# A change to a kernel

A Trainium2 kernel in raw Bass. Each change is traced through the code before it is run; then its result is given, and at the end why.

## The inputs

From the reference program:

~~~python
kernel_name = 'mk_perceiver_d1_seqx_r8_c4ef7a'
~~~

The reference program's inputs, by name, type and shape:

~~~text
x: float32 [32, 64, 128]
ctx_1024: float32 [32, 128, 128]
mask_SxS2_ik0: int32 [64, 128]
L0_xattn_Wq: float32 [128, 128]
L0_xattn_bq: float32 [128]
L0_xattn_Wk: float32 [128, 128]
L0_xattn_bk: float32 [128]
L0_xattn_Wv: float32 [128, 128]
L0_xattn_bv: float32 [128]
L0_xattn_Wo: float32 [128, 128]
L0_xattn_bo: float32 [128]
L0_attn_A: float32 [32]
L0_attn_Wb: float32 [128, 32]
L0_attn_bb: float32 [32]
L0_attn_Wc: float32 [32, 128]
L0_attn_bc: float32 [128]
L0_attn_Wd: float32 [128, 128]
L0_attn_bd: float32 [128]
L0_attn_Wdelta: float32 [128, 32]
L0_attn_bdelta: float32 [32]
L0_ffn_routers: float32 [4, 128, 16]
L0_ffn_W1: float32 [16, 128, 512]
L0_ffn_W2: float32 [16, 512, 128]
~~~

## The kernel

This version passes the check below. Parts that the changes do not touch are left out, as marked.

~~~python
from contextlib import ExitStack
import concourse.bass as bass
from concourse import mybir
P = 128
F32 = mybir.dt.float32
BF16 = mybir.dt.bfloat16
I32 = mybir.dt.int32
ACT = mybir.ActivationFunctionType
ALU = mybir.AluOpType
AX = mybir.AxisListType.X
EPS = 1e-5
MASKED = -1e30
# ... lines 13 to 15 left out
def perceiver_block(nc, x, ctx, mask, Wq, bq, Wk, bk, Wv, bv, Wo, bo, A, Wb, bb, Wc, bc, Wd, bd,
                    Wdelta, bdelta, routers, W1, W2, out):
    B, S, D = x.shape
    T = ctx.shape[1]
    HD = D // HEADS
    H = A.shape[0]
    L, _, E = routers.shape
    FF = W1.shape[2]
    N = B * S
    NT = N // P
    BT = P // S
    NG = P // H
    GT = NT // NG
    GW = GT * P
    PIECES = NT + E - 1
    PC = 32
    FC = FF // P
# ... lines 33 to 39 stand in the diff
    ROW = 132
    OLD, GATE, ID = D, D + 1, D + 2
    region = nc.dram_tensor("expert_rows", (E * N, ROW), F32, kind="Internal").ap()
    token_rows = nc.dram_tensor("token_rows", (N, ROW), F32, kind="Internal").ap()
# ... lines 44 to 47 left out
    with ExitStack() as stack:
# ... lines 49 to 52 left out
        banks = [stack.enter_context(nc.psum_tensor(f"bank{i}", [P, 512], F32)) for i in range(8)]
        wq, wk, wv, wo, wd = (sb(n, [P, D]) for n in ("wq", "wk", "wv", "wo", "wd"))
        wdl, wb = sb("wdl", [D, H]), sb("wb", [D, H])
        wc_own = sb("wc_own", [P, NG, D])
# ... lines 57 to 63 left out
        ident = sb("ident", [P, P])
        ones = sb("ones", [P, P])
# ... lines 66 to 75 left out
        iota_r = sb("iota_r", [P, P])
        iota_j = sb("iota_j", [P, PC])
        iota_e1 = sb("iota_e1", [1, E])
        region_at = sb("region_at", [P, E])
        region_part = sb("region_part", [P, E], BF16)
        sorted_pos = sb("sorted_pos", [P, NT])
        not_first = sb("not_first", [P, GW])
        not_first16 = sb("not_first16", [P, 256])
        xs = sb("xs", [P, NT, D])
        cur = sb("cur", [P, NT, D])
        curT = sb("curT", [P, N])
# ... lines 87 to 98 left out
        vm = sb("vm", [P, 3, BT * 4, 160])
# ... lines 100 to 105 left out
        decay = sb("decay", [P, GW // S, S + 1])
        ex, eq, nth, rk = (sb(n, [P, 256]) for n in ("ex", "eq", "nth", "rk"))
        ohb = sb("ohb", [P, 256], BF16)
        nmx, mx, sm, place, hop, counts, ends, shift = (
            sb(n, [P, 16]) for n in ("nmx", "mx", "sm", "place", "hop", "counts", "ends", "shift"))
        place_i, source_i, token_i = (sb(n, [P, NT], I32) for n in ("place_i", "source_i", "token_i"))
        expert_at, piece_at = (sb(n, [P, NT]) for n in ("expert_at", "piece_at"))
        xin = sb("xin", [P, NT, ROW])
# ... lines 114 to 118 left out
        vals = sb("vals", [P, NT, 2], BF16)
        oht = sb("oht", [P, NT, NT], BF16)
        carried = sb("carried", [P, NT, 2, NT], BF16)
# ... lines 122 to 128 left out
        pcmp = sb("pcmp", [1, PC, E - 1])
        pexp, pexp_tile = sb("pexp", [1, PC]), sb("pexp_tile", [1, PC])
        piece_expert = sb("piece_expert", [1, PC], I32)
        piece_tile = sb("piece_tile", [1, PC], I32)
# ... lines 133 to 145 stand in the diff
        s = dict(zip(names, [sem(n) for n in names]))
        ctx_loaded = [sem(f"ctx_loaded{u}") for u in range(2)]
# ... lines 148 to 154 left out
        later_weights = [
            (wdl[:], Wdelta), (wb[:], Wb), (wd[:], Wd), (rt[:], routers.rearrange("l d e -> d l e")),
            (bcr[:], bc.partition_broadcast(P)), (bdr[:], bd.partition_broadcast(P))]
        later_weights += [(dst[g * H:(g + 1) * H, :], src) for g in range(NG)
                          for dst, src in ((wc_own[:, g, :], Wc), (bdl4, col(bdelta)), (bb4, col(bb)),
# ... lines 160 to 172 stand in the diff
            return banks[2] if b == len(PARTS) - 1 else banks[5]
        def logits_bank(r, b):
            return banks[(4, 6)[b % 2] if r == 0 else (1, 4)[b % 2]]
        def experts(a, z):
            return slice(a * E, z * E)
# ... lines 178 to 193 left out
        def _(sp):
            sp.dma_start(xs[:, 0:FIRST, :], x_t[:, 0:FIRST, :]).then_inc(s["x_first_loaded"], 16)
            def load_ctx(t, u, first, last):
                if t >= 2:
                    wait_alone(sp, s["tr_done"], t - 1)
                sp.dma_start(cx[:, u, :, :], ctx_t[:, ds(t * BT, BT), :]).then_inc(ctx_loaded[u], 16)
            def clear_region(e):
                sp.dma_start(region[e * N:(e + 1) * N, :].rearrange("(p k n) d -> p k (n d)", p=P, k=4),
                             zero_rows[:].unsqueeze(1).broadcast_to([P, 4, 4 * ROW])) \
                    .then_inc(s["region_cleared"], 16)
            load_ctx(0, 0, True, False)
            for dst, src in attention_weights:
# ... lines 206 to 227 stand in the diff
        @block.gpsimd
# ... lines 229 to 271 stand in the diff
                    for r in range(4):
                        pool.wait_ge(scored[r], t - 1)
                for b in range(BT):
                    last = g.tensor_tensor(
                        qm[:, u, b, :, :], qT[:, u, b * S:(b + 1) * S].unsqueeze(1).broadcast_to([P, 4, S]),
                        own_head[:].unsqueeze(2).broadcast_to([P, 4, S]), ALU.mult)
# ... lines 278 to 280 left out
            def xln_tile(t, u):
                if t >= 2:
                    pool.wait_ge(s["tr_done"], t - 1)
                g.tensor_scalar(xln[:, u, :], tile_of(t), mean[:, ds(t, 1)], rstd[:, ds(t, 1)],
                                ALU.subtract, ALU.mult).then_inc(s["xln_ready"], 1)
            def add_out_bias(t):
                pool.wait_ge(s["xln_ready"], t + 1)
                g.tensor_tensor(tile_of(t), tile_of(t), bor[:], ALU.add).then_inc(s["xo_ready"], 1)
# ... lines 289 to 296 left out
            xln_tile(1, 1)
            xln_tile(2, 0)
# ... lines 299 to 310 stand in the diff
            wait_normalised(pool, 0, 2)
            wait_normalised(pool, 0, 3)
            g.tensor_tensor(xs[:], xs[:], bcr[:].unsqueeze(1).broadcast_to([P, NT, D]), ALU.add) \
                .then_inc(s["xb_ready"], 1)
            g.memset(yrows[1][:, :, D:ROW], 1.0).then_inc(s["yrow_consts"], 1)
            pool.wait_ge(s["yrow_consts"], 1)
            g.tensor_copy(yrows[1][:, :, ID], sorted_pos[:]).then_inc(s["ids_ready"], 1)
            pool.wait_ge(s["ids_ready"], 1)
            def scatter_rows(r):
# ... lines 320 to 325 stand in the diff
                            in_=yrows[(r + 1) % 2][:, t, :], in_offset=None).then_inc(s["scattered"], 16)
            def gather_rows(layer):
                for t in range(NT):
                    if t == 0 and layer == 0:
                        pool.wait_ge(s["source_ready"], 1)
                        pool.wait_ge(s["rows_stored"], 16)
                    elif t == 0:
                        pool.wait_ge(s["source_ready"], 2 * layer)
                        pool.wait_ge(s["scattered"], layer * 16 * NT)
                    elif t >= 4:
                        if t == 4 and layer > 0:
                            pool.wait_ge(s["source_ready"], 2 * layer + 1)
                        pool.wait_ge(s["xT_mm"], layer * NT + t - 3)
# ... lines 339 to 350 left out
            def finish_rows():
                for t in range(NT):
                    pool.wait_ge(gathered[t], L * 16)
                g.tensor_copy(token_i[:], xin[:, :, ID]).then_inc(s["token_ready"], 1)
                pool.wait_ge(s["token_ready"], 1)
                pool.wait_ge(s["x2_stored"], 16)
                for t in range(ADDED, NT):
                    pool.wait_ge(s["y_ready"], (L - 1) * PIECES + t)
# ... lines 359 to 362 left out
                for t in range(ADDED):
                    pool.wait_ge(s["out_row"], t + 1)
                    g.indirect_dma_start(
                        out=out_rows, out_offset=bass.IndirectOffsetOnAxis(ap=token_i[:, t:t + 1], axis=0),
                        in_=yrows[0][:, t, 0:D], in_offset=None, compute_op=ALU.add).then_inc(s["out_scattered"], 16)
                for t in range(ADDED, NT):
                    pool.wait_ge(s["out_row"], t + 1)
                    g.indirect_dma_start(
# ... lines 371 to 376 stand in the diff
                    carry_ids(layer)
                    if layer == 0:
# ... lines 379 to 383 left out
        def _(act):
            a = nc.scalar
            def std_of(n, tiles):
                act.wait_ge(s["stats_ready"], n)
                a.activation(rstd[:, tiles], rstd[:, tiles], ACT.Sqrt).then_inc(s["sqrt_ready"], 1)
            def normalise_odd_quarters(nth, into):
                act.wait_ge(s["offset_ready"], nth + 1)
                for q in (1, 3):
                    for t in range(4 * q, 4 * q + 4):
                        last = a.activation(into[:, t, 0:D], xs[:, t, :], ACT.Identity, bias=offset[:, t:t + 1],
                                            scale=rstd[:, t:t + 1])
                    last.then_inc(s["ln_odd"], 1)
            step = [0]
            std_of(1, slice(0, FIRST))
            act.wait_ge(s["w_loaded"], W_ATT)
            a.mul(bqc[:], bqc[:], float(HD) ** -0.5).then_inc(s["act_step"], 1)
            step[0] += 1
            act.wait_ge(s["act_step"], step[0])
            def evac_qk(t, u):
# ... lines 403 to 409 left out
                a.activation(qT[:, u, :], banks[7][:, 0:P], ACT.Identity, bias=bqc[:, 0:1],
                             scale=float(HD) ** -0.5)
                a.activation(kT[:, u, :], banks[7][:, P:3 * P], ACT.Identity, bias=bkc[:, 0:1],
                             scale=1.0).then_inc(s["qk_evac"], 1)
# ... lines 414 to 422 left out
            def evac_pt(t, r):
# ... lines 424 to 426 left out
                a.copy(ppT[:, r, :], banks[4][:, :]).then_inc(s["pt_evac_act"], 1)
# ... lines 428 to 442 left out
            def evac_tiles():
                for q in (1, 3):
                    act.wait_ge(s["t_done"], q + 1)
                    a.copy(curT[:, q * 512:(q + 1) * 512], banks[q][:, :]).then_inc(s["t_evac"], 1)
# ... lines 447 to 449 left out
            act.wait_ge(s["later_loaded"], W_LATER)
            a.activation(a_tmp[:, 0:1], a4[:], ACT.Abs).then_inc(s["act_step"], 1)
            step[0] += 1
            act.wait_ge(s["act_step"], step[0])
            a.activation(a_tmp[:, 1:2], a_tmp[:, 0:1], ACT.Exp, scale=-1.0)
            act.wait_ge(s["scan_mm"], 1)
            a.activation(sC[:], banks[4][:, :], ACT.Abs, bias=bdl4[:, 0:1]).then_inc(s["scan_abs"], 1)
            act.wait_ge(s["scan_abs"], 1)
            a.activation(sC[:], sC[:], ACT.Exp, scale=-1.0).then_inc(s["act_step"], 1)
            step[0] += 1
            act.wait_ge(s["act_step"], step[0])
            a.activation(sC[:], sC[:], ACT.Ln, bias=1.0)
            a.activation(a_tmp[:, 2:3], a_tmp[:, 1:2], ACT.Ln, bias=1.0).then_inc(s["scan_soft"], 1)
            act.wait_ge(s["scan_cum"], 1)
            a.activation(decay[:, :, 1:S + 1], sD[:].rearrange("p (b t) -> p b t", t=S), ACT.Exp,
# ... lines 465 to 485 stand in the diff
            def evac_yT(layer, t):
                act.wait_ge(s["yT_mm"], layer * NT + t + 1)
                if t >= 2:
                    act.wait_ge(s["logits_done"], (layer + 1) * NT + t - 1)
                a.copy(yT[:, t % 2, :], banks[0][:, 0:P]).then_inc(s["yT_evac"], 1)
            def one_layer(layer):
                routes = layer + 1 < L
                act.wait_ge(s["pieces_ready"], layer + 1)
                def step(i):
                    if i < PIECES:
                        e = entry(piece_expert, i, mybir.EngineType.Activation, E - 1)
                        if i >= 2:
                            act.wait_ge(s["h_mm"], layer * PIECES + (i - 1))
                        a.copy(w1_piece[:, i % 2, :], w1[:, ds(e * FF, FF)]).then_inc(s["w1_staged"], 1)
                    if i < NT:
                        act.wait_ge(s["xT_mm"], layer * NT + (i + 1))
                        a.copy(xT[:, i * P:(i + 1) * P], banks[i % 2][:, 0:P]).then_inc(s["xT_evac"], 1)
                    if 0 <= i - 1 < PIECES:
                        j = i - 1
                        act.wait_ge(s["h_mm"], layer * PIECES + (j + 1))
                        if j >= 2:
                            act.wait_ge(s["h_ready"], layer * PIECES + (j - 1))
                        a.activation(th[:, j % 2, :], banks[2 + j % 2][:, :], ACT.Tanh, scale=0.5) \
                            .then_inc(s["tanh_done"], 1)
                    if routes and 0 <= i - 18 < NT - 1:
                        evac_yT(layer, i - 18)
                    if routes:
                        for b in ending(i - 19):
                            exponentials(layer + 1, b)
                piece_steps(step)
                if routes:
                    evac_yT(layer, NT - 1)
                    exponentials(layer + 1, 4)
            act.wait_ge(s["w1_loaded"], 16 * E)
            for layer in range(L):
                one_layer(layer)
# ... lines 522 to 528 stand in the diff
                if t == 1:
                    pe.wait_ge(s["a_evac"], 1)
                elif t >= 2:
                    pe.wait_ge(s["v_evac"], t - 1)
                nc.tensor.transpose(banks[5][:, 0:P], xln[:, u, :], ident[:])
                nc.tensor.transpose(banks[5][:, P:2 * P], cx[:, u, 0, :], ident[:])
# ... lines 535 to 643 left out
            pe.wait_ge(s["consts_dve"], 2)
# ... lines 645 to 650 left out
            def stay_warm(bank, products):
                for n in range(products):
                    mm(bank[:, :].rearrange("p (k t) -> p k t", k=4), onesb[:],
                       trib[:].unsqueeze(1).broadcast_to([P, 4, P]), start=True, stop=True)
# ... lines 655 to 664 left out
            pe.wait_ge(s["later_loaded"], W_LATER)
            for w, bank in ((wdl, banks[4]), (wb, banks[5])):
                for g in range(NG):
                    last = mm(bank[H * g:H * (g + 1), :], w[:], curT[:, g * GW:(g + 1) * GW],
                              start=True, stop=True)
                last.then_inc(s["scan_mm"], 1)
# ... lines 671 to 677 stand in the diff
                last = mm(banks[k // 4][:, (k % 4) * P:(k % 4 + 1) * P], sC[:, c * P:(c + 1) * P],
                          wc_own[:, g, :], start=False, stop=(k % 4 == 3))
                if k % 4 == 3:
                    last.then_inc(s["scan_out"], 1)
            stay_warm(banks[7], 24)
            pe.wait_ge(s["x2_ready"], 4)
            def ranks_at_once():
# ... lines 685 to 698 stand in the diff
                    last = mm(banks[4][:, 0:2 * NT], ohr[:, k, :],
                              carried[:, k, :, :].rearrange("p v j -> p (v j)"), start=(k == 0), stop=(k == NT - 1))
                last.then_inc(s["inv_done"], 1)
            def ranks(r, b):
                a, z = PARTS[b]
# ... lines 704 to 709 left out
                if b >= 1:
                    pe.wait_ge(s["place_ready"], nth_placed(r, b - 1))
# ... lines 712 to 714 left out
                pe.wait_ge(s["oh_ready"], nth_part(r, b))
                for k in range(a, z):
# ... lines 717 to 719 left out
                    last = mm(blocks(k, k + 1), trib[:], hot, start=False, stop=(k == z - 1))
                last.then_inc(s["rank_done"], 1)
            def logits(r, t, b, rowsT):
                mm(logits_bank(r, b)[:, experts(t, t + 1)], rowsT, rt[:, r, :], start=True, stop=True) \
                    .then_inc(s["logits_done"], 1)
# ... lines 725 to 734 stand in the diff
            invert()
            stay_warm(banks[7], 12)
            pe.wait_ge(s["w2_loaded"], 16 * E)
            def one_layer(layer):
                routes = layer + 1 < L
                r = layer + 1
                pe.wait_ge(s["pieces_ready"], layer + 1)
# ... lines 742 to 745 left out
                def transpose_y(t):
                    pe.wait_ge(s["y_ready"], count(t + E))
                    if t >= 1:
                        pe.wait_ge(s["yT_evac"], layer * NT + t)
                    nc.tensor.transpose(banks[0][:, 0:P], yrows[layer % 2][:, t, 0:D], ident[:]) \
                        .then_inc(s["yT_mm"], 1)
                def logits_y(t):
                    b = part_of(t)
                    pe.wait_ge(s["yT_evac"], layer * NT + t + 1)
                    if b >= 2 and t == PARTS[b][0]:
# ... lines 756 to 762 stand in the diff
                        else:
                            pe.wait_ge(s["scaled"], (layer - 1) * NT + i + 1)
                        if i >= 2:
# ... lines 766 to 771 stand in the diff
                            pe.wait_ge(s["xT_evac"], layer * NT + (j + 1))
                        pe.wait_ge(s["w1_staged"], count(j + 1))
                        if j >= 2:
                            pe.wait_ge(s["h_ready"], count(j - 1))
                        for c in range(FC):
                            last = mm(banks[2 + j % 2][:, c * P:(c + 1) * P],
                                      w1_piece[:, j % 2, c * P:(c + 1) * P], xT[:, ds(tile_of[j] * P, P)],
                                      start=True, stop=True)
# ... lines 780 to 785 stand in the diff
                        j = i - 2
                        e = entry(piece_expert, j, mybir.EngineType.PE, E - 1)
                        pe.wait_ge(s["h_ready"], count(j + 1))
                        if j >= 2:
                            pe.wait_ge(s["y_ready"], count(j - 1))
                        for c in range(FC):
                            last = mm(banks[6 + j % 2][:, 0:D], hh[:, j % 2, c * P:(c + 1) * P],
                                      w2[:, ds(e * FF + c * P, P)], start=(c == 0), stop=(c == FC - 1))
                        last.then_inc(s["y_mm"], 1)
                    if routes and 0 <= i - 18 < NT - 1:
                        logits_y(i - 18)
                    if routes:
                        for b in ending(i - 20):
                            ranks(r, b)
# ... lines 800 to 809 left out
        def _(dve):
            v = nc.vector
            step = [0]
            def link(ins):
                ins.then_inc(s["dve_step"], 1)
                step[0] += 1
                dve.wait_ge(s["dve_step"], step[0])
            def tile_stats(t):
                return v.bn_stats(st[:, ds(t, 1), :].rearrange("p a k -> p (a k)"),
                                  xs[:, ds(t, 1), :].rearrange("p a d -> p (a d)")).then_inc(s["x_stats"], 1)
            def finish_stats(n, done, tiles):
# ... lines 821 to 828 left out
                v.scalar_tensor_tensor(r, gap, 0.25, r, ALU.mult, ALU.add).then_inc(s["stats_ready"], 1)
# ... lines 830 to 840 left out
            def normalise(out, t):
                return v.tensor_scalar(out, xs[:, ds(t, 1), :].rearrange("p a d -> p (a d)"),
                                       mean[:, ds(t, 1)],
                                       rstd[:, ds(t, 1)], ALU.subtract, ALU.mult)
            dve.wait_ge(s["x_first_loaded"], 16)
            for t in range(FIRST):
# ... lines 847 to 853 stand in the diff
                for b in range(BT):
                    v.tensor_copy(bvr2[:, b * D:(b + 1) * D], bvr[:])
                v.tensor_scalar(mask_bias[:], mask_i[:], 0.0, MASKED, ALU.is_equal, ALU.mult)
                link(v.tensor_scalar(keep[:], mask_i[:], 0.0, None, ALU.not_equal))
                v.tensor_reduce(out=keep_any[:], in_=keep[:], axis=AX, op=ALU.max).then_inc(s["consts_dve"], 1)
# ... lines 859 to 866 left out
            def scores_max(t, r, first):
# ... lines 868 to 870 left out
                v.tensor_reduce(out=nmax[:, r, :], in_=banks[r][:, :].rearrange("p (k t) -> p k t", k=4),
                                axis=AX, op=ALU.max, negate=True).then_inc(s["nmax_ready"], 1)
# ... lines 873 to 883 left out
            def attention_out(t, u):
# ... lines 885 to 889 left out
                v.tensor_tensor(attnT[:, u, :], banks[6][:, 0:P], rden[:], ALU.mult).then_inc(s["attn_ready"], 1)
# ... lines 891 to 922 left out
            finish_stats(2, NT, slice(FIRST, NT))
            invert_std(2, slice(FIRST, NT))
            each_tile(tile)
            attention_out(NT - 2, 0)
            residual(NT - 2, 0)
# ... lines 928 to 933 stand in the diff
            normalise_even_quarters(cur)
            for q in (0, 2):
                dve.wait_ge(s["t_done"], q + 1)
                v.tensor_copy(curT[:, q * 512:(q + 1) * 512], banks[q][:, :]).then_inc(s["t_evac"], 1)
            dve.wait_ge(s["scan_abs"], 1)
            link(v.tensor_scalar(sA[:], banks[4][:, :], bdl4[:, 0:1], 0.0, ALU.add, ALU.max))
# ... lines 940 to 947 left out
            v.scalar_tensor_tensor(sB[:], banks[5][:, :], bb4[:, 0:1], sA[:], ALU.add, ALU.mult) \
# ... lines 949 to 951 left out
            link(v.tensor_tensor(sB[:].rearrange("p (b t) -> p b t", t=S),
                                 sB[:].rearrange("p (b t) -> p b t", t=S), decay[:, :, 0:S], ALU.mult))
# ... lines 954 to 964 stand in the diff
            finish_stats(4, 3 * NT, slice(0, NT))
            invert_std(4, slice(0, NT))
            normalise_even_quarters(yrows[1])
            def by_expert(ap):
                return ap.rearrange("p (k e) -> p k e", e=E)
            def over_e(ap, n):
                return ap.unsqueeze(2).broadcast_to([P, n, E])
            def over_k(ap, n):
                return ap.unsqueeze(1).broadcast_to([P, n, E])
# ... lines 974 to 984 stand in the diff
                n, cols = z - a, experts(a, z)
                dve.wait_ge(s["ex_ready"], nth_part(r, b))
                link(v.tensor_reduce(out=mx[:, a:z], in_=by_expert(ex[:, cols]), axis=AX, op=ALU.max))
                link(v.tensor_tensor(by_expert(eq[:, cols]), by_expert(ex[:, cols]), over_e(mx[:, a:z], n),
                                     ALU.is_equal))
                link(v.tensor_tensor_scan(nth[:, cols], not_first16[:, cols], eq[:, cols], 0.0, ALU.mult, ALU.add))
                v.scalar_tensor_tensor(ohb[:, cols], nth[:, cols], 1.0, eq[:, cols], ALU.is_equal, ALU.mult) \
                    .then_inc(s["oh_ready"], 1)
# ... lines 993 to 998 left out
            def weigh_at_once():
# ... lines 1000 to 1002 left out
                v.scalar_tensor_tensor(yrows[1][:, :, GATE], mx[:], 0.5, sm[:], ALU.mult, ALU.mult) \
                    .then_inc(s["gates_ready"], 1)
            def put(r, b):
# ... lines 1006 to 1010 left out
                v.tensor_copy(place_i[:, a:z], place[:, a:z]).then_inc(s["place_ready"], 1)
            def sources(a, z):
# ... lines 1013 to 1017 left out
                v.tensor_tensor(source_i[:, a:z], hop[:, a:z], sorted_pos[:, a:z], ALU.add) \
                    .then_inc(s["source_ready"], 1)
            def scale(layer, t):
                dve.wait_ge(gathered[t], (layer + 1) * 16)
                v.tensor_scalar(xin[:, t, 0:D], xin[:, t, 0:D], xin[:, t, OLD:OLD + 1], None, ALU.mult) \
                    .then_inc(s["scaled"], 1)
            def find_tokens():
                dve.wait_ge(s["rank_mm"], 1)
# ... lines 1026 to 1028 left out
                link(v.tensor_tensor(by_expert(rk[:]), by_expert(banks[5][:, 0:NT * E]), over_k(starts[:], NT),
                                     ALU.add))
                link(v.tensor_tensor(rk[:], rk[:], ohb[:], ALU.mult))
                link(v.tensor_reduce(out=place[:], in_=by_expert(rk[:]), axis=AX, op=ALU.add))
                link(v.tensor_copy(place_i[:], place[:]))
                v.tensor_scalar(row_i[:], place_i[:], P - 1, None, ALU.bitwise_and)
                link(v.tensor_scalar(tile_i[:], place_i[:], P.bit_length() - 1, None, ALU.logical_shift_right))
# ... lines 1036 to 1045 stand in the diff
                                    row_i[:, a].unsqueeze(2).broadcast_to([P, NT // 2, P]), ALU.is_equal) \
                        .then_inc(s["inv_in"], 1)
                link(v.tensor_tensor(ends_cmp[:], over_e(sorted_pos[:], NT), over_k(ends[:], NT), ALU.is_ge))
                dve.wait_ge(s["inv_done"], 1)
                inv = banks[4][:, 0:2 * NT].rearrange("p (v j) -> p v j", v=2)
                link(v.tensor_copy(token[:], inv[:, 0, :]))
                v.tensor_tensor(source_i[:], inv[:, 1, :], token[:], ALU.add).then_inc(s["source_ready"], 1)
            def begin_layer(layer):
# ... lines 1054 to 1063 left out
                link(v.tensor_tensor(pcmp[:], iota_j[0:1, :].unsqueeze(2).broadcast_to([1, PC, E - 1]),
                                     first_piece[:, 0:E - 1].unsqueeze(1).broadcast_to([1, PC, E - 1]),
                                     ALU.is_ge))
                link(v.tensor_reduce(out=pexp[:], in_=pcmp[:], axis=AX, op=ALU.add))
                v.tensor_copy(piece_expert[:], pexp[:])
                link(v.tensor_tensor(pexp_tile[:], iota_j[0:1, :], pexp[:], ALU.subtract))
                v.tensor_scalar(piece_tile[:], pexp_tile[:], float(NT - 1), None, ALU.min) \
# ... lines 1071 to 1084 stand in the diff
                begin_layer(layer)
                def count(j):
                    return layer * PIECES + j
                def finish(t):
                    dve.wait_ge(s["y_ready"], count(t + E))
                    if t >= ADDED:
                        dve.wait_ge(x2_gathered[t], 16)
                        v.scalar_tensor_tensor(yrows[0][:, t, 0:D], yrows[layer % 2][:, t, 0:D],
                                               xin[:, t, GATE:GATE + 1], yrows[0][:, t, 0:D], ALU.mult, ALU.add) \
                            .then_inc(s["out_row"], 1)
                    else:
                        v.tensor_scalar(yrows[0][:, t, 0:D], yrows[layer % 2][:, t, 0:D], xin[:, t, GATE:GATE + 1],
                                        None, ALU.mult).then_inc(s["out_row"], 1)
                def step(i):
                    if layer > 0 and i + 2 < NT:
                        scale(layer, i + 2)
                    if 0 <= i - 1 < PIECES:
                        j = i - 1
                        dve.wait_ge(s["tanh_done"], count(j + 1))
                        if j >= 2:
                            dve.wait_ge(s["y_mm"], count(j - 1))
                        v.scalar_tensor_tensor(hh[:, j % 2, :], th[:, j % 2, :], 1.0, banks[2 + j % 2][:, :],
                                               ALU.add, ALU.mult).then_inc(s["h_ready"], 1)
                    if 0 <= i - 2 < PIECES:
                        j = i - 2
                        tile_of = entry(piece_tile, j, mybir.EngineType.DVE, NT - 1)
                        dve.wait_ge(s["y_mm"], count(j + 1))
                        if j >= 1:
                            dve.wait_ge(s["y_ready"], count(j))
                        sorted_tile = yrows[layer % 2][:, ds(tile_of, 1), 0:D].rearrange("p a d -> p (a d)")
                        v.scalar_tensor_tensor(sorted_tile, banks[6 + j % 2][:, 0:D], wpiece[:, j:j + 1],
                                               sorted_tile, ALU.mult, ALU.add).then_inc(s["y_ready"], 1)
                    if routes:
                        for b in ending(i - 18):
                            largest(r, b)
                        for b in ending(i - 19):
                            choose(r, b)
                            weigh(r, b)
                        for b in ending(i - 21):
                            put(r, b)
                    elif 0 <= i - 17 < NT:
                        finish(i - 17)
                piece_steps(step)
                if routes:
                    put(r, 3)
                    largest(r, 4)
                    choose(r, 4)
                    weigh(r, 4)
                    put(r, 4)
# ... lines 1134 to 1148 stand in the diff
_INS = ['x', 'ctx_1024', 'mask_SxS2_ik0', 'L0_xattn_Wq', 'L0_xattn_bq', 'L0_xattn_Wk', 'L0_xattn_bk',
        'L0_xattn_Wv', 'L0_xattn_bv', 'L0_xattn_Wo', 'L0_xattn_bo', 'L0_attn_A', 'L0_attn_Wb',
# ... lines 1151 to 1168 left out
~~~

## The check

Each version is built for the chip and then run in the instruction-level simulator with its race detector on. The run must end, and the outputs must be finite and agree with the reference within bounds. A version can fail by a data race, a semaphore race, a deadlock, NaN or inf, wrong values, a read of memory that it has not written, or a refusal by the build. The simulator fills memory that was never written with NaN and refuses most reads of bytes that still belong to an earlier tile. The race detector takes semaphore waits and drains, with what follows from them, as order. Queue order serves between TensorE's matmuls and transposes, except in the row-tile case below; on another engine it does not order a compute instruction's write after an earlier compute instruction's read, whatever the distance. It also counts as data races, when nothing orders them, two engines on one PSUM bank and 32-partition quadrant, reads included; two matmuls from different row tiles of one tiling mode into one bank and quadrant; and two Pool instructions in which different Q7 cores both read or both write the same 16 partitions, the cores being counted from each operand's start partition. A wait on an engine's compute instruction covers its earlier compute instructions. Most reads of SBUF or PSUM bytes last written under another tensor's name are refused, padding included.

## Change 1, to the kernel above

~~~diff
--- before.py
+++ after.py
@@ -33,7 +33,7 @@
     FIRST = 4
     ADDED = NT - 6
     PARTS = [(0, 4), (4, 7), (7, 10), (10, 13), (13, 16)]
-    QUARTERS = [(4 * q, 4 * q + 4) for q in range(4)]
+    HALVES = [(0, 8), (8, 16)]
     assert D == P and T == P and S * 2 == P and NG == 4 and E == 16 and L % 2 == 0
     x_t = x.rearrange("b s d -> (b s) d").rearrange("(t p) d -> p t d", p=P)
     ctx_t = ctx.rearrange("b t d -> t b d")
@@ -133,13 +133,13 @@
         xT = vm[:].rearrange("p u n x -> p (u n x)")[:, 0:N]
         th, hh, w1_piece = pp[:, 0:2, :], pp[:, 2:4, :], ppT[:, 0:2, :]
         names = """x_first_loaded x_loaded w_loaded later_loaded w1_loaded w2_loaded stored rows_stored
-            consts_pool consts_dve consts_mm dve_step act_step
+            consts_pool consts_late consts_dve consts_mm dve_step act_step
             stats_ready sqrt_ready offset_ready ln_even ln_odd
             xln_ready tr_done a_evac qk_done v_done qk_evac v_evac qm_ready exp_done
             pt_done pt_evac_dve pt_evac_act od_done attn_ready wo_done x_updated x_stats xb_ready
             t_done t_evac scan_mm scan_abs scan_soft scan_cum scan_b scan_exp scan_h scan_out x2_ready
             yrow_consts region_cleared y_zeroed ids_ready yT_mm yT_evac logits_done rmax_ready ex_ready oh_ready rank_done
-            place_ready source_ready pieces_ready scaled scattered x2_stored zeros_ready gates_ready rank_mm oht_ready inv_in inv_done token_ready out_row out_scattered
+            place_ready source_ready pieces_ready scaled scattered x2_stored zeros_ready gates_ready rank_mm oht_ready inv_in carried_ready inv_done token_ready out_row out_scattered
             nmax_ready xo_ready rden_ready rstd_ready
             waited_alone xT_mm xT_evac w1_staged h_mm tanh_done h_ready y_mm y_ready
             """.split()
@@ -160,13 +160,14 @@
                                            (a4, col(A)))]
         W_ATT = 16 * len(attention_weights)
         W_LATER = 16 * len(later_weights)
+        assert len(later_weights) <= 3 * (NT - 4)
         def each_tile(body):
             for t in range(NT):
                 body(t, t % 2, first=t == 0, last=t == NT - 1)
         def parts(r):
-            return QUARTERS if r == 0 else PARTS
+            return HALVES if r == 0 else PARTS
         def nth_part(r, b):
-            return b + 1 + (0 if r == 0 else len(QUARTERS) + (r - 1) * len(PARTS))
+            return b + 1 + (0 if r == 0 else len(HALVES) + (r - 1) * len(PARTS))
         def nth_placed(r, b):
             return b + 1 + (r - 1) * len(PARTS)
         def rank_bank(b):
@@ -206,22 +207,23 @@
                 sp.dma_start(dst, src).then_inc(s["w_loaded"], 16)
             load_ctx(1, 1, True, False)
             sp.dma_start(xs[:, FIRST:NT, :], x_t[:, FIRST:NT, :]).then_inc(s["x_loaded"], 16)
-            sp.wait_ge(s["consts_pool"], 1)
-            for dst, src in later_weights:
-                sp.dma_start(dst, src).then_inc(s["later_loaded"], 16)
             for t in range(2, NT):
                 load_ctx(t, t % 2, False, False)
                 for e in ([2 * t - 4, 2 * t - 3] if t < 4 else [t]):
                     sp.dma_start(w1[:, e * FF:(e + 1) * FF], W1[e]).then_inc(s["w1_loaded"], 16)
                     sp.dma_start(w2[:, e * FF:(e + 1) * FF].rearrange("p (c d) -> p c d", c=FC),
                                  W2[e].rearrange("(c p) d -> p c d", p=P)).then_inc(s["w2_loaded"], 16)
+                if t == 4:
+                    sp.wait_ge(s["consts_late"], 2)
+                for dst, src in later_weights[3 * (t - 4):3 * (t - 3)] if t >= 4 else []:
+                    sp.dma_start(dst, src).then_inc(s["later_loaded"], 16)
             sp.wait_ge(s["zeros_ready"], 1)
             sp.wait_ge(s["x_updated"], NT)
             for e in range(E - 4):
                 clear_region(e)
             sp.wait_ge(s["x2_ready"], 4)
             sp.dma_start(out_t, xs[:]).then_inc(s["x2_stored"], 16)
-            sp.wait_ge(s["xT_mm"], NT - 2)
+            sp.wait_ge(s["xT_mm"], NT)
             for e in range(E - 4, E):
                 clear_region(e)
             sp.wait_ge(s["x2_stored"], 16)
@@ -229,43 +231,47 @@
         def _(pool):
             g = nc.gpsimd
             g.memset(ident[:], 0.0)
-            g.memset(ones[:], 1.0)
             g.memset(onesb[:], 1.0)
             g.memset(head_of[:], 1.0)
             g.memset(head_ones[:], 0.0)
-            g.memset(vm[:], 0.0)
-            g.memset(wc_own[:], 0.0)
-            g.memset(not_first[:], 1.0)
-            g.memset(not_first16[:], 1.0)
-            g.memset(decay[:], 1.0).then_inc(s["consts_pool"], 1)
-            for dst, pat, base, cm in [
-                    (iota_r[:], [[1, P]], 0, 0),
-                    (iota_j[:], [[1, PC]], 0, 0), (iota_e1[:], [[1, E]], 1, 0),
-                    (sorted_pos[:], [[P, NT]], 0, 1),
-                    (vals[:, :, 0], [[0, NT]], 0, 1), (vals[:, :, 1], [[P, NT]], 0, 0),
-                    (region_at[:], [[N, E]], 0, 0), (region_part[:], [[N // P, E]], 0, 0)]:
-                last = g.iota(dst, pattern=pat, base=base, channel_multiplier=cm,
-                              allow_small_or_imprecise_dtypes=True)
-            last.then_inc(s["consts_pool"], 1)
-            pool.wait_ge(s["consts_pool"], 2)
+            g.memset(vm[:], 0.0).then_inc(s["consts_pool"], 1)
+            pool.wait_ge(s["consts_pool"], 1)
             g.affine_select(out=ident[:], in_=ident[:], compare_op=ALU.not_equal, fill=1.0, base=0,
                             pattern=[[-1, P]], channel_multiplier=1)
             g.affine_select(out=trib[:], in_=onesb[:], compare_op=ALU.is_gt, fill=0.0, base=0,
                             pattern=[[1, P]], channel_multiplier=-1)
             g.affine_select(out=head_of[:], in_=head_of[:], compare_op=ALU.is_ge, fill=0.0, base=0,
                             pattern=[[-HD, HEADS]], channel_multiplier=1).then_inc(s["consts_pool"], 1)
-            pool.wait_ge(s["consts_pool"], 3)
+            pool.wait_ge(s["consts_pool"], 2)
             g.affine_select(out=head_of[:], in_=head_of[:], compare_op=ALU.is_ge, fill=0.0, base=HD - 1,
                             pattern=[[HD, HEADS]], channel_multiplier=-1)
-            nf = not_first[:].rearrange("p (b t) -> p b t", t=S)
-            g.memset(nf[:, :, 0:1], 0.0)
-            nf16 = not_first16[:].rearrange("p (e k) -> p e k", k=NT)
-            g.memset(nf16[:, :, 0:1], 0.0)
             for c in range(2):
                 g.tensor_tensor(pair_rows[:, c * S:(c + 1) * S], ident[:, 0:S], ident[:, S:P], ALU.add)
             for j in range(4):
                 last = g.memset(head_ones[:, j, j * HD:(j + 1) * HD], 1.0)
             last.then_inc(s["consts_pool"], 1)
+            def late_constants():
+                g.memset(ones[:], 1.0)
+                g.memset(wc_own[:], 0.0)
+                g.memset(not_first[:], 1.0)
+                g.memset(not_first16[:], 1.0)
+                g.memset(decay[:], 1.0).then_inc(s["consts_late"], 1)
+                pool.wait_ge(s["consts_late"], 1)
+                nf = not_first[:].rearrange("p (b t) -> p b t", t=S)
+                g.memset(nf[:, :, 0:1], 0.0)
+                nf16 = not_first16[:].rearrange("p (e k) -> p e k", k=NT)
+                g.memset(nf16[:, :, 0:1], 0.0)
+                iotas()
+            def iotas():
+                for dst, pat, base, cm in [
+                        (iota_r[:], [[1, P]], 0, 0),
+                        (iota_j[:], [[1, PC]], 0, 0), (iota_e1[:], [[1, E]], 1, 0),
+                        (sorted_pos[:], [[P, NT]], 0, 1),
+                        (vals[:, :, 0], [[0, NT]], 0, 1), (vals[:, :, 1], [[P, NT]], 0, 0),
+                        (region_at[:], [[N, E]], 0, 0), (region_part[:], [[N // P, E]], 0, 0)]:
+                    last = g.iota(dst, pattern=pat, base=base, channel_multiplier=cm,
+                                  allow_small_or_imprecise_dtypes=True)
+                last.then_inc(s["consts_late"], 1)
             def queries(t, u):
                 pool.wait_ge(s["qk_evac"], t + 1)
                 if t >= 2:
@@ -299,12 +305,14 @@
             pool.wait_ge(s["w_loaded"], W_ATT)
             for t in range(3):
                 add_out_bias(t)
+            late_constants()
             pool.wait_ge(s["consts_dve"], 1)
             queries(0, 0)
             queries(1, 1)
             pool.wait_ge(s["rstd_ready"], 2)
             xln_tile(3, 1)
             add_out_bias(3)
+            pool.wait_ge(s["consts_late"], 2)
             g.memset(zero_rows[:], 0.0).then_inc(s["zeros_ready"], 1)
             g.memset(yrows[0][:], 0.0).then_inc(s["y_zeroed"], 1)
             each_tile(pool_tile)
@@ -320,6 +328,8 @@
                 for b, (a, z) in enumerate(parts(r)):
                     pool.wait_ge(s["place_ready"], nth_placed(r, b))
                     for t in range(a, z):
+                        if t > a and b < 3:
+                            pool.wait_ge(s["y_ready"], (r - 1) * PIECES + z + 19 + (t - a))
                         g.indirect_dma_start(
                             out=region,
                             out_offset=bass.IndirectOffsetOnAxis(ap=place_i[:, t:t + 1], axis=0),
@@ -371,6 +381,11 @@
                         out=out_rows, out_offset=bass.IndirectOffsetOnAxis(ap=token_i[:, t:t + 1], axis=0),
                         in_=yrows[0][:, t, 0:D], in_offset=None).then_inc(s["out_scattered"], 16)
                 pool.wait_ge(s["out_scattered"], 16 * NT)
+            pool.wait_ge(s["oht_ready"], 1)
+            for n in range(2):
+                last = g.tensor_tensor(carried[:, :, n, :], oht[:],
+                                       vals[:, :, n:n + 1].broadcast_to([P, NT, NT]), ALU.mult)
+            last.then_inc(s["carried_ready"], 1)
             for layer in range(L):
                 gather_rows(layer)
                 if layer + 1 < L:
@@ -465,21 +480,26 @@
                          scale=-1.0).then_inc(s["scan_exp"], 1)
             act.wait_ge(s["scan_b"], 1)
             a.activation(sA[:], sD[:], ACT.Exp).then_inc(s["scan_exp"], 1)
+            for q in range(4):
+                act.wait_ge(s["scan_out"], q + 1)
+                a.copy(xs[:, 4 * q:4 * q + 4, :].rearrange("p t d -> p (t d)"), banks[q][:, :]) \
+                    .then_inc(s["x2_ready"], 1)
             std_of(4, slice(0, NT))
             normalise_odd_quarters(1, yrows[1])
             def exponentials(r, b):
                 a0, z = parts(r)[b]
                 act.wait_ge(s["rmax_ready"], nth_part(r, b))
-                for t in range(a0, z):
-                    last = a.activation(ex[:, experts(t, t + 1)], logits_bank(r, b)[:, experts(t, t + 1)], ACT.Exp,
-                                        bias=nmx[:, t:t + 1], scale=1.0 if r == 0 else xin[:, t, GATE:GATE + 1])
+                if r == 0:
+                    last = a.activation(ex[:, experts(a0, z)], ex[:, experts(a0, z)], ACT.Exp)
+                else:
+                    for t in range(a0, z):
+                        last = a.activation(ex[:, experts(t, t + 1)], logits_bank(r, b)[:, experts(t, t + 1)],
+                                            ACT.Exp, bias=nmx[:, t:t + 1], scale=xin[:, t, GATE:GATE + 1])
                 last.then_inc(s["ex_ready"], 1)
             for q in (0, 2):
                 act.wait_ge(s["t_done"], 4 + q + 1)
                 a.copy(curT[:, q * 512:(q + 1) * 512], banks[q][:, :]).then_inc(rowsT_evac[q], 1)
-                if q == 2:
-                    exponentials(0, 0)
-            for b in range(1, 4):
+            for b in range(2):
                 exponentials(0, b)
             act.wait_ge(s["gates_ready"], 1)
             a.dma_start(token_rows.rearrange("(t p) d -> p t d", p=P), yrows[1][:]).then_inc(s["rows_stored"], 16)
@@ -522,7 +542,7 @@
         @block.tensor
         def _(pe):
             mm = nc.tensor.matmul
-            pe.wait_ge(s["consts_pool"], 4)
+            pe.wait_ge(s["consts_pool"], 3)
             def transposes_in(t, u):
                 pe.wait_ge(s["xln_ready"], t + 1)
                 pe.wait_ge(ctx_loaded[u], (t - u) * 8 + 16)
@@ -671,7 +691,10 @@
             for k in range(NT):
                 mm(banks[k // 4][:, (k % 4) * P:(k % 4 + 1) * P], curT[:, k * P:(k + 1) * P], wd[:],
                    start=(k % 4 == 0), stop=False)
-            stay_warm(banks[7], 14)
+            pe.wait_ge(s["xb_ready"], 1)
+            for k in range(NT):
+                mm(banks[k // 4][:, (k % 4) * P:(k % 4 + 1) * P], ident[:], xs[:, k, :], start=False, stop=False)
+            stay_warm(banks[7], 8)
             pe.wait_ge(s["scan_h"], 1)
             for k in range(NT):
                 g, c = k // GT, k % GT
@@ -685,14 +708,15 @@
                 def blocks(a, z):
                     return banks[5][:, a * E:z * E]
                 for k in range(NT):
-                    if k % 4 == 0:
-                        pe.wait_ge(s["oh_ready"], nth_part(0, k // 4))
+                    if k % 8 == 0:
+                        pe.wait_ge(s["oh_ready"], nth_part(0, k // 8))
                     hot = ohb[:, experts(k, k + 1)]
                     mm(blocks(k + 1, NT + 1).rearrange("p (k e) -> p k e", e=E), onesb[:],
                        hot.unsqueeze(1).broadcast_to([P, NT - k, E]), start=(k == 0), stop=False)
                     last = mm(blocks(k, k + 1), trib[:], hot, start=False, stop=(k == NT - 1))
                 last.then_inc(s["rank_mm"], 1)
             def invert():
+                pe.wait_ge(s["carried_ready"], 1)
                 for k in range(NT):
                     if k % (NT // 2) == 0:
                         pe.wait_ge(s["inv_in"], k // (NT // 2) + 1)
@@ -725,10 +749,8 @@
             transpose_tiles(yrows[1], lambda q: wait_normalised(pe, 1, q))
             for q in range(4):
                 pe.wait_ge(rowsT_evac[q], 1)
-                if q >= 2:
-                    pe.wait_ge(s["ex_ready"], nth_part(0, q - 2))
                 for t in range(4 * q, 4 * q + 4):
-                    logits(0, t, q, curT[:, t * P:(t + 1) * P])
+                    logits(0, t, q // 2, curT[:, t * P:(t + 1) * P])
             stay_warm(banks[7], 4)
             ranks_at_once()
             stay_warm(banks[7], 16)
@@ -756,7 +778,7 @@
                         pe.wait_ge(s["ex_ready"], nth_part(r, b - 2))
                     logits(r, t, b, yT[:, t % 2, :])
                 tile_of = [entry(piece_tile, 0, mybir.EngineType.PE, NT - 1)]
-                def step(i):
+                def transpose_x(i):
                     if i < NT:
                         if layer == 0:
                             pe.wait_ge(gathered[i], 16)
@@ -766,6 +788,9 @@
                             pe.wait_ge(s["xT_evac"], layer * NT + (i - 1))
                         nc.tensor.transpose(banks[i % 2][:, 0:P], xin[:, i, 0:D], ident[:]) \
                             .then_inc(s["xT_mm"], 1)
+                def step(i):
+                    if i != 1:
+                        transpose_x(i)
                     if 0 <= i - 1 < PIECES:
                         j = i - 1
                         if j < NT:
@@ -780,6 +805,8 @@
                             if c == 1 and i < PIECES:
                                 tile_of.append(entry(piece_tile, i, mybir.EngineType.PE, NT - 1))
                         last.then_inc(s["h_mm"], 1)
+                    if i == 1:
+                        transpose_x(i)
                     if routes and 0 <= i - 18 < NT - 1:
                         transpose_y(i - 18)
                     if 0 <= i - 2 < PIECES:
@@ -847,7 +874,7 @@
                 tile_stats(t)
             finish_stats(1, FIRST, slice(0, FIRST))
             def make_masks():
-                dve.wait_ge(s["consts_pool"], 4)
+                dve.wait_ge(s["consts_pool"], 3)
                 v.tensor_reduce(out=own_head[:], in_=head_of[:].rearrange("p (g j) -> p j g", j=4), axis=AX,
                                 op=ALU.add).then_inc(s["consts_dve"], 1)
                 dve.wait_ge(s["w_loaded"], W_ATT)
@@ -928,6 +955,7 @@
             attention_out(NT - 1, 1)
             residual(NT - 1, 1)
             dve.wait_ge(s["later_loaded"], W_LATER)
+            dve.wait_ge(s["consts_late"], 2)
             link(v.tensor_tensor(bcr[:], bcr[:], bdr[:], ALU.add))
             finish_stats(3, 2 * NT, slice(0, NT))
             invert_std(3, slice(0, NT))
@@ -954,11 +982,7 @@
             link(v.tensor_tensor_scan(sC[:], not_first[:], sB[:], 0.0, ALU.mult, ALU.add))
             dve.wait_ge(s["scan_exp"], 2)
             v.tensor_tensor(sC[:], sC[:], sA[:], ALU.mult).then_inc(s["scan_h"], 1)
-            dve.wait_ge(s["xb_ready"], 1)
             for q in range(4):
-                dve.wait_ge(s["scan_out"], q + 1)
-                xq = xs[:, 4 * q:4 * q + 4, :].rearrange("p t d -> p (t d)")
-                v.tensor_tensor(xq, banks[q][:, :], xq, ALU.add).then_inc(s["x2_ready"], 1)
                 dve.wait_ge(s["x2_ready"], q + 1)
                 for t in range(4 * q, 4 * q + 4):
                     tile_stats(t)
@@ -974,11 +998,12 @@
             def largest(r, b):
                 a, z = parts(r)[b]
                 dve.wait_ge(s["logits_done"], r * NT + z)
-                last = v.tensor_reduce(out=nmx[:, a:z], in_=by_expert(logits_bank(r, b)[:, experts(a, z)]), axis=AX,
-                                       op=ALU.max, negate=True)
+                logits = by_expert(logits_bank(r, b)[:, experts(a, z)])
+                link(v.tensor_reduce(out=nmx[:, a:z], in_=logits, axis=AX, op=ALU.max, negate=True))
                 if r > 0:
-                    link(last)
                     last = v.tensor_tensor(nmx[:, a:z], nmx[:, a:z], xin[:, a:z, GATE], ALU.mult)
+                else:
+                    last = v.tensor_tensor(by_expert(ex[:, experts(a, z)]), logits, over_e(nmx[:, a:z], z - a), ALU.add)
                 last.then_inc(s["rmax_ready"], 1)
             def choose(r, b):
                 a, z = parts(r)[b]
@@ -1036,10 +1061,6 @@
                 v.tensor_tensor(oht[:], iota_r[:, 0:NT].unsqueeze(1).broadcast_to([P, NT, NT]),
                                 tile_i[:].unsqueeze(2).broadcast_to([P, NT, NT]), ALU.is_equal) \
                     .then_inc(s["oht_ready"], 1)
-                dve.wait_ge(s["oht_ready"], 1)
-                for n in range(2):
-                    v.tensor_tensor(carried[:, :, n, :], oht[:],
-                                    vals[:, :, n:n + 1].broadcast_to([P, NT, NT]), ALU.mult)
                 for half in range(2):
                     a = slice(half * NT // 2, (half + 1) * NT // 2)
                     v.tensor_tensor(ohr[:, a, :], iota_r[:].unsqueeze(1).broadcast_to([P, NT // 2, P]),
@@ -1071,14 +1092,15 @@
                     .then_inc(s["pieces_ready"], 1)
                 if layer > 0:
                     sources(4, NT)
-                    scale(layer, 0)
-                    scale(layer, 1)
                 link(v.tensor_reduce(out=expert_at[:], in_=ends_cmp[:], axis=AX, op=ALU.add))
                 link(v.tensor_tensor(piece_at[:], expert_at[:], iota_r[:, 0:NT], ALU.add))
                 link(v.tensor_tensor(piece_hot[:], iota_j[:].unsqueeze(2).broadcast_to([P, PC, NT]),
                                      piece_at[:].unsqueeze(1).broadcast_to([P, PC, NT]), ALU.is_equal))
                 link(v.tensor_reduce(out=wpiece[:], in_=piece_hot[:], axis=AX, op=ALU.add))
                 dve.wait_ge(s["y_zeroed"], layer + 1)
+                if layer > 0:
+                    scale(layer, 0)
+                    scale(layer, 1)
             def one_layer(layer):
                 routes = layer + 1 < L
                 r = layer + 1
@@ -1134,15 +1156,10 @@
             for q in (1, 3):
                 dve.wait_ge(s["t_done"], 4 + q + 1)
                 v.tensor_copy(curT[:, q * 512:(q + 1) * 512], banks[q][:, :]).then_inc(rowsT_evac[q], 1)
-                if q == 1:
-                    largest(0, 0)
+            largest(0, 0)
             largest(0, 1)
             choose(0, 0)
-            largest(0, 2)
             choose(0, 1)
-            largest(0, 3)
-            choose(0, 2)
-            choose(0, 3)
             weigh_at_once()
             for layer in range(L):
                 one_layer(layer)
~~~

### Trace

1. Hunks, in order.
   - `QUARTERS` becomes `HALVES`; `parts` and `nth_part` follow.
   - Semaphores `consts_late` and `carried_ready` are added.
   - An assert on the `later_weights` length is added. SP issues those loads three per trip from t=4, after `consts_late` 2.
   - SP's last `xT_mm` wait before the region clears goes from NT-2 to NT.
   - Pool splits its constants; `consts_pool` now ends at 3.
   - `late_constants()` is called after the first three bias adds. A `consts_late` 2 wait precedes `zero_rows`.
   - `scatter_rows` gains `y_ready` waits.
   - Pool computes `carried`.
   - ACT evacuates banks 0-3 into `xs`. In route 0 it exponentiates `ex` in place.
   - PE adds `ident` x `xs` into banks 0-3, waits on `carried_ready`, writes route-0 logits by halves (banks 4, 6), and moves transpose 1 behind the h products of piece 0.
   - DVE drops the x2 add and the `carried` products, writes `ex` in `largest(0, b)`, moves `scale` 0 and 1 below the `y_zeroed` wait, and reorders its route-0 calls.

2. Early constants. The `vm` memset increments to 1 and the wait on 1 covers `ident`, `onesb`, `head_of` and `head_ones`. The three selects end at 2, and the wait on 2 precedes the second `head_of` select and the `pair_rows` reads of `ident`. The final memset gives 3. PE and DVE wait for 3, the new total. No printed wait still asks for 4.

3. Late constants: could a reader come first? `late_constants` increments once after `decay`, waits 1, clears the strided columns, runs the iotas and increments to 2. DVE waits 2 before any scan or routing use. SP waits 2 before DMAs into `wc_own`, and PE reads `wc_own` behind `later_loaded`. ACT writes `decay` behind DVE's `scan_cum`. Pool reads `vals` after its own wait on 2. The users of `ones` are in left-out lines; none is printed before `late_constants`. `iotas` is defined after the function that names it but before the call, so the closure resolves.

4. Can SP's wait at t=4 block? By then ctx 0 to 4 and the attention weights have been issued. `load_ctx(4)` needs `tr_done` 3. Pool must reach `late_constants`, which needs `xln_tile(2)` (`tr_done` 1) and `w_loaded`. Neither needs the late weights. `tr_done` 3 needs transposes of tiles 0-2. Tile 3's ctx is already issued. No cycle.

5. Number of late loads: 6 plus NG times the tuples `wc_own`, `bdl4`, `bb4`, `a4` = 6 + 16 = 22, within 36. Slices from t=4: [0:3], [3:6], ..., t=11 gives [21:24], one entry. All 22 are issued, so `W_LATER` = 352 is reached. DVE and PE wait for the whole total.

6. Residual through PE. For bank 0: k=0 has start=True and clears the bits; k=1..3 overwrite their cleared columns. The `ident` products then find set bits and add, as the Trainium skill's PSUM page says for flags 0, and the `sC` products add again with stop at k%4==3. `ident.T @ xs[:, k, :]` is `xs[:, k, :]`, [128,128] fp32, layout [token, D], the same as `wd`'s product. The sum equals the removed DVE add.

7. Is `xs` ordered? Pool's bias add increments `xb_ready` and PE waits 1 before reading. PE increments `scan_out` for bank q after its last product; ACT waits q+1 and only then writes `xs` quarter q. Earlier PE reads of that quarter are covered by that increment, and Pool's write follows transitively. Normalising reads of old `xs` precede Pool's add through `wait_normalised`. DVE waits `x2_ready` q+1 for stats; SP and PE wait 4. ACT's own later read of `xs` sits behind `std_of(4)`, which waits on DVE's stats. PE writes bank q+1 or 7 while ACT reads bank q, so no bank clash.

8. Cycle check on that: PE's `xb_ready` needs Pool, which needs `wait_normalised(0,2)` and `(0,3)`, both earlier in ACT and DVE. `scan_out` needs `scan_h`, needing `scan_exp` 2, which ACT issues before its new loop. Closed.

9. Route-0 logits. t=0..7 go to bank 4, t=8..15 to bank 6, columns `experts(t,t+1)`. Each start=True product stands alone, so cleared bits cost nothing. PE never returns to bank 4 while DVE may read it: `invert` writes it after `inv_in`, issued by DVE after `largest`. The dropped `ex_ready` waits guarded a reuse that no longer exists, and ACT no longer reads these banks in route 0. `largest(0,0)` waits `logits_done` 8; `(0,1)` waits 16, needing quarter 3, copied by DVE before the call.

10. The new `ex` write: the reduce is linked, so `nmx` is visible. The add has one PSUM input and one broadcast SBUF input, shapes [128,8,16], fp32: legal. ACT waits `rmax_ready` 1 or 2, exps in place and increments `ex_ready`; `choose` waits the same number. The halves use disjoint columns. The value is exp(logit - max), as before. Counts for route 1 start at 3 on `rmax_ready`, `ex_ready` and `oh_ready` alike, all through `nth_part`. `ranks_at_once` waits 1 at k=0 and 2 at k=8.

11. `carried` on Pool: DVE increments `oht_ready`; Pool waits, multiplies twice on bf16 SBUF and increments `carried_ready`; PE waits before `invert`. All Q7 cores keep to their own partitions. Pool stands before `gather_rows(0)`, whose `source_ready` needs this product, so the placement is right. `row_i` reads on DVE stay covered by the link on `tile_i`, a later instruction.

12. Scatter waits: PIECES = 31. For r=1: b=0, t=1..3 gives 24, 25, 26; b=1, 27 and 28; b=2, 30 and 31. The maximum equals the layer's total. Pieces of that layer depend on gathers already issued by Pool, so DVE reaches 31 without a scatter. For r=2 the offset adds 31 and matches.

13. Transpose 1 moved: at i=1 PE waits `xT_evac` 1 and `w1_staged` 1, both from ACT's step 0 or its w1 copy. ACT's step 1 waits `xT_mm` 2, which PE issues after h piece 0 without needing it. h uses bank 2, the transpose bank 1. At i=2 order is as before. SP's wait for `xT_mm` 16 is reached in layer 0, whose transposes need gathers from `token_rows`, not the clears.

14. `scale` below `y_zeroed`. Does Pool raise `y_zeroed` to layer+1 only after gather t=4, which waits `xT_mm` layer*NT+1? PE's transpose needs `scaled`, so that would be a cycle. The increments for layers past 0 are in left-out lines; a place is available in the omitted body of `carry_ids`, before `scatter_rows`, which would be free of it. Printed lines show no cycle; this remains the open point. `wpiece` work between reads neither `xin` nor `scaled`.

15. Weighing. No printed fault appears. The riskiest new access is ACT's write of `xs` against PE's reads and Pool's add, closed by `act.wait_ge(s["scan_out"], q + 1)` behind `pe.wait_ge(s["xb_ready"], 1)`. The residual risk is a hang through the unseen `y_zeroed` increment, or an unseen early use of `ones`. The forecast is that the version passes.

Verdict before the run: it passes the check (chance of passing: 77 in 100).

### Result

The version passed the check. It also gave the right result on a Trainium2 chip.

## Why change 1 passed

A near version deadlocked:

~~~text
DeadlockException: Deadlock detected!
simulate(): machine quiescent with 31 timeline(s) still parked — deadlock:
  core 0 I-13534: parked on SemWait { wait: SyncWait { sync_type: semaphore, id: 147, ant_name: Some("x2_ready"), wait_mode: sem_ge_imm, wait_value: Some(1), wait_reg: None }, receive_overhead_ns: 7 }
  core 0 I-1649: parked on SemWait { wait: SyncWait { sync_type: semaphore, id: 114, ant_name: Some("stats_ready"), wait_mode: sem_ge_imm, wait_value: Some(4), wait_reg: None }, receive_overhead_ns: 8 }
[cut]
~~~

From that version to this one:

~~~diff
--- before.py
+++ after.py
@@ -481,5 +481,4 @@
             act.wait_ge(s["scan_b"], 1)
             a.activation(sA[:], sD[:], ACT.Exp).then_inc(s["scan_exp"], 1)
-            std_of(4, slice(0, NT))
             for q in range(4):
                 act.wait_ge(s["scan_out"], q + 1)
~~~

It holds because ACT fills `xs` before it asks for statistics of it. The change moves the x2 write from DVE to ACT: `act.wait_ge(s["scan_out"], q + 1)`, then `a.copy(...)` with `.then_inc(s["x2_ready"], 1)`. DVE now only waits `x2_ready` q+1, runs `tile_stats`, and reaches `finish_stats(4, 3 * NT, slice(0, NT))`, which raises `stats_ready` to 4. `std_of(4, slice(0, NT))` waits for that 4, so it must stand after the four copies, as it does here.

The near version differs only by one more `std_of(4, slice(0, NT))`, placed before the loop; the repair removes that line and adds none. ACT, an in-order queue, then waits for `stats_ready` 4 before any copy, while DVE waits for `x2_ready` 1, which only the first copy gives. The message shows both waits: I-13534 on `x2_ready` 1 (likely DVE) and I-1649 on `stats_ready` 4 (likely ACT).

The deciding rule, that a wait stops everything behind it on its engine, follows from the code and the message; the PSUM skill page calls the ScalarE and VectorE queues strict FIFO. `scan_out` does not depend on this loop: `scan_h` needs `scan_exp` 2, which ACT issues earlier. The near version on a chip: not run.

The trace in hindsight. The forecast was right. Step 7 comes nearest to the deciding place: it puts ACT's later read behind `std_of(4)` and DVE's stats behind `x2_ready`. Step 8, the cycle check, covers `xb_ready` and `scan_exp` but leaves out the `x2_ready` and `stats_ready` pair, so the real hang risk is not closed explicitly.

Step 7 is false in "PE writes bank q+1 or 7 while ACT reads bank q": PE does not wait for ACT between banks, so it may be in any bank from q+1 to 3, or in 7. The absence of a clash stands.

Step 14 rests on left-out lines for the later `y_zeroed` increments and guesses at their place; step 3 leaves early users of `ones` open. The pass settles both doubts for this version.

To carry over. When a write is moved from one engine to another, list the waits already on the receiving engine's queue, and check that none placed ahead of the write needs a result computed from it.
